# Attention pass: the rescaling exponent of the running sums, split over VectorE, GpSimd and ScalarE

A Trainium2 kernel in raw Bass, reviewed for correctness before it was run.

## The reference

~~~python
import numpy as np
import jax
import jax.numpy as jnp
def _softmax(x, axis=-1):
    return jax.nn.softmax(x, axis=axis)
def _gelu(x):
    return jax.nn.gelu(x, approximate=True)
def _silu(x):
    return jax.nn.silu(x)
def _sigmoid(x):
    return jax.nn.sigmoid(x)
def _layernorm(x, axis=-1, eps=1e-05):
    m = jnp.mean(x, axis=axis, keepdims=True)
    v = jnp.var(x, axis=axis, keepdims=True)
    return (x - m) / jnp.sqrt(v + eps)
def _scatter_add(tgt, idx, src, axis=0):
    return tgt.at[idx].add(src)
def _segment_sum(src, seg, n):
    return jax.ops.segment_sum(src, seg, n)
kernel_name = 'mk_gnn_resnorm_d4_gnn_r16_f676d5'
def setup_inputs(seed: int=0):
    np.random.seed(seed)
    _w = jnp.asarray
    def _rec_inputs():
        import jax
        import jax.numpy as jnp
        _gk = jax.random.key(seed)
        x = -0.0009044 + 1 * jax.random.normal(jax.random.fold_in(_gk, 1), (6250, 16), jnp.float32)
        src = jax.random.randint(jax.random.fold_in(_gk, 2), (200000,), 0, 6250, jnp.int32)
        dst = jnp.minimum((6250 * jax.random.uniform(jax.random.fold_in(_gk, 3), (200000,)) ** 2.0).astype(jnp.int32), 99999)
        _o = jnp.argsort(dst, stable=True)
        src = src[_o]
        dst = dst[_o]
        edge_attr_16 = -3.57403e-05 + 0.999761 * jax.random.normal(jax.random.fold_in(_gk, 12), (200000, 16), jnp.float32)
        edge_weight = -0.000107899 + 1.00008 * jax.random.normal(jax.random.fold_in(_gk, 14), (200000,), jnp.float32)
        edge_weight1 = jax.random.uniform(jax.random.fold_in(_gk, 15), (200000, 1), jnp.float32, 0.0, 1)
        return (x, src, dst, edge_attr_16, edge_weight, edge_weight1)
    x, src, dst, edge_attr_16, edge_weight, edge_weight1 = _rec_inputs()
    def _L0_gnn_setup():
        import jax, jax.numpy as jnp
        import numpy as np
        N_NODES = 6250
        N_EDGES = 200000
        D_FEAT = 16
        key = jax.random.key(seed)
        k1, k2, k3, k4 = jax.random.split(key, 4)
        x = jax.random.normal(k1, (N_NODES, D_FEAT), dtype=jnp.float32)
        edge_weight = jax.random.normal(k2, (N_EDGES,), dtype=jnp.float32)
        src = jax.random.randint(k3, (N_EDGES,), 0, N_NODES, dtype=jnp.int64)
        dst = jax.random.randint(k4, (N_EDGES,), 0, N_NODES, dtype=jnp.int64)
        return {'x': x, 'edge_weight': edge_weight, 'src': src, 'dst': dst}
    _L0_gnn_all = _L0_gnn_setup()
    _L0_gnn_in = {k: v for k, v in _L0_gnn_all.items() if k in ()}
    del _L0_gnn_all
    def _L1_gnn_setup():
        import jax, jax.numpy as jnp
        import numpy as np
        N_NODES = 1875
        N_EDGES = 18750
        IN_FEATS = 16
        OUT_FEATS = 16
        EDGE_DIM = 16
        key = jax.random.key(seed)
        ks = jax.random.split(key, 8)
        feat = jax.random.normal(ks[0], (N_NODES, IN_FEATS), dtype=jnp.float32)
        efeat = jax.random.normal(ks[1], (N_EDGES, EDGE_DIM), dtype=jnp.float32)
        W_msg = jax.random.normal(ks[2], (EDGE_DIM, IN_FEATS * OUT_FEATS), dtype=jnp.float32) * 0.1
        b_msg = jnp.zeros((IN_FEATS * OUT_FEATS,), dtype=jnp.float32)
        W_attn = jax.random.normal(ks[3], (EDGE_DIM, IN_FEATS * OUT_FEATS), dtype=jnp.float32) * 0.1
        b_attn = jnp.zeros((IN_FEATS * OUT_FEATS,), dtype=jnp.float32)
        src = jax.random.randint(ks[4], (N_EDGES,), 0, N_NODES, dtype=jnp.int32)
        dst = jax.random.randint(ks[5], (N_EDGES,), 0, N_NODES, dtype=jnp.int32)
        return {'feat': feat, 'efeat': efeat, 'W_msg': W_msg, 'b_msg': b_msg, 'W_attn': W_attn, 'b_attn': b_attn, 'src': src, 'dst': dst}
    _L1_gnn_all = _L1_gnn_setup()
    _L1_gnn_in = {k: v for k, v in _L1_gnn_all.items() if k in ('W_msg', 'b_msg', 'W_attn', 'b_attn')}
    del _L1_gnn_all
    def _L2_gnn_setup():
        import jax, jax.numpy as jnp
        import numpy as np
        N_NODES = 12500
        N_RAND_EDGES = 400000
        D = 16
        key = jax.random.key(seed)
        k1, k2, k3, k4, k5, k6 = jax.random.split(key, 6)
        inputs = jax.random.normal(k1, (N_NODES, D), dtype=jnp.float32)
        src_r = jax.random.randint(k2, (N_RAND_EDGES,), 0, N_NODES, dtype=jnp.int32)
        dst_r = jax.random.randint(k3, (N_RAND_EDGES,), 0, N_NODES, dtype=jnp.int32)
        loop = jnp.arange(N_NODES, dtype=jnp.int32)
        src = jnp.concatenate([src_r, loop])
        dst = jnp.concatenate([dst_r, loop])
        E = src.shape[0]
        timestamp = jax.random.uniform(k4, (E, 1), dtype=jnp.float32)
        W = jax.random.normal(k5, (D, D), dtype=jnp.float32) * (1.0 / np.sqrt(D))
        b = jax.random.normal(k6, (D,), dtype=jnp.float32) * 0.01
        return {'inputs': inputs, 'timestamp': timestamp, 'W': W, 'b': b, 'src': src, 'dst': dst}
    _L2_gnn_all = _L2_gnn_setup()
    _L2_gnn_in = {k: v for k, v in _L2_gnn_all.items() if k in ('W', 'b')}
    del _L2_gnn_all
    def _L3_gnn_setup():
        import jax, jax.numpy as jnp
        import numpy as np
        N_NODES = 12500
        N_EDGES = 200000
        F_IN = 16
        N_CLASSES = 16
        def _gin_conv(x, src, dst, eps, wa, ba, wb, bb, n_nodes):
            agg = jax.ops.segment_sum(x[src], dst, num_segments=n_nodes)
            h = (1.0 + eps) * x + agg
            h = jax.nn.relu(h @ wa + ba) @ wb + bb
            return h
        key = jax.random.key(seed)
        ks = jax.random.split(key, 8)
        s = 1.0 / np.sqrt(F_IN)
        return {'x': jax.random.normal(ks[0], (N_NODES, F_IN), dtype=jnp.float32), 'edge_index': jax.random.randint(ks[1], (2, N_EDGES), 0, N_NODES, dtype=jnp.int32), 'eps1': jnp.zeros((), dtype=jnp.float32), 'w1a': jax.random.normal(ks[2], (F_IN, 16), dtype=jnp.float32) * s, 'b1a': jnp.zeros((16,), dtype=jnp.float32), 'w1b': jax.random.normal(ks[3], (16, 16), dtype=jnp.float32) * 0.25, 'b1b': jnp.zeros((16,), dtype=jnp.float32), 'eps2': jnp.zeros((), dtype=jnp.float32), 'w2a': jax.random.normal(ks[4], (16, N_CLASSES), dtype=jnp.float32) * 0.25, 'b2a': jnp.zeros((N_CLASSES,), dtype=jnp.float32), 'w2b': jax.random.normal(ks[5], (N_CLASSES, N_CLASSES), dtype=jnp.float32) * 0.25, 'b2b': jnp.zeros((N_CLASSES,), dtype=jnp.float32)}
    _L3_gnn_all = _L3_gnn_setup()
    _L3_gnn_in = {k: v for k, v in _L3_gnn_all.items() if k in ('eps1', 'w1a', 'b1a', 'w1b', 'b1b', 'eps2', 'w2a', 'b2a', 'w2b', 'b2b')}
    del _L3_gnn_all
    return {'x': x, 'src': src, 'dst': dst, 'edge_attr_16': edge_attr_16, 'edge_weight': edge_weight, 'edge_weight1': edge_weight1, 'L1_gnn_W_msg': _L1_gnn_in['W_msg'], 'L1_gnn_b_msg': _L1_gnn_in['b_msg'], 'L1_gnn_W_attn': _L1_gnn_in['W_attn'], 'L1_gnn_b_attn': _L1_gnn_in['b_attn'], 'L2_gnn_W': _L2_gnn_in['W'], 'L2_gnn_b': _L2_gnn_in['b'], 'L3_gnn_eps1': _L3_gnn_in['eps1'], 'L3_gnn_w1a': _L3_gnn_in['w1a'], 'L3_gnn_b1a': _L3_gnn_in['b1a'], 'L3_gnn_w1b': _L3_gnn_in['w1b'], 'L3_gnn_b1b': _L3_gnn_in['b1b'], 'L3_gnn_eps2': _L3_gnn_in['eps2'], 'L3_gnn_w2a': _L3_gnn_in['w2a'], 'L3_gnn_b2a': _L3_gnn_in['b2a'], 'L3_gnn_w2b': _L3_gnn_in['w2b'], 'L3_gnn_b2b': _L3_gnn_in['b2b']}
def reference(x, src, dst, edge_attr_16, edge_weight, edge_weight1, L1_gnn_W_msg, L1_gnn_b_msg, L1_gnn_W_attn, L1_gnn_b_attn, L2_gnn_W, L2_gnn_b, L3_gnn_eps1, L3_gnn_w1a, L3_gnn_b1a, L3_gnn_w1b, L3_gnn_b1b, L3_gnn_eps2, L3_gnn_w2a, L3_gnn_b2a, L3_gnn_w2b, L3_gnn_b2b):
    import jax
    import jax.numpy as jnp
    def _L0_gnn_ref(x, edge_weight, src, dst):
        import jax, jax.numpy as jnp
        import numpy as np
        N_NODES = 6250
        N_EDGES = 200000
        D_FEAT = 16
        m = jnp.tanh(x[src] * edge_weight[:, None])
        return jax.ops.segment_sum(m, dst, num_segments=x.shape[0])
    def _L1_gnn_ref(feat, efeat, W_msg, b_msg, W_attn, b_attn, src, dst):
        import jax, jax.numpy as jnp
        import numpy as np
        N_NODES = 1875
        N_EDGES = 18750
        IN_FEATS = 16
        OUT_FEATS = 16
        EDGE_DIM = 16
        N, in_f = feat.shape
        E = efeat.shape[0]
        w_m = (efeat @ W_msg + b_msg).reshape(E, in_f, -1)
        w_a = (efeat @ W_attn + b_attn).reshape(E, in_f, -1)
        h_src = feat[src][:, :, None]
        e1 = w_m * h_src
        e2 = w_a * h_src
        seg_max = jax.ops.segment_max(e2, dst, num_segments=N)
        ex = jnp.exp(e2 - seg_max[dst])
        denom = jax.ops.segment_sum(ex, dst, num_segments=N)
        attn = ex / denom[dst]
        ft = jax.ops.segment_sum(e1 * attn, dst, num_segments=N)
        return ft.sum(axis=1)
    def _L2_gnn_ref(inputs, timestamp, W, b, src, dst):
        import jax, jax.numpy as jnp
        import numpy as np
        N_NODES = 12500
        N_RAND_EDGES = 400000
        D = 16
        msg = inputs[src] * timestamp
        h = jax.ops.segment_max(msg, dst, num_segments=inputs.shape[0])
        return h @ W.T + b
    def _L3_gnn_ref(x, edge_index, eps1, w1a, b1a, w1b, b1b, eps2, w2a, b2a, w2b, b2b):
        import jax, jax.numpy as jnp
        import numpy as np
        N_NODES = 12500
        N_EDGES = 200000
        F_IN = 16
        N_CLASSES = 16
        def _gin_conv(x, src, dst, eps, wa, ba, wb, bb, n_nodes):
            agg = jax.ops.segment_sum(x[src], dst, num_segments=n_nodes)
            h = (1.0 + eps) * x + agg
            h = jax.nn.relu(h @ wa + ba) @ wb + bb
            return h
        src, dst = (edge_index[0], edge_index[1])
        n = x.shape[0]
        h = jax.nn.relu(_gin_conv(x, src, dst, eps1, w1a, b1a, w1b, b1b, n))
        h = _gin_conv(h, src, dst, eps2, w2a, b2a, w2b, b2b, n)
        return jax.nn.log_softmax(h, axis=1)
    edge_index = jnp.stack([src, dst])
    x = _layernorm(x + _L0_gnn_ref(x, edge_weight, src, dst), axis=-1)
    x = _layernorm(x + _L1_gnn_ref(x, edge_attr_16, L1_gnn_W_msg, L1_gnn_b_msg, L1_gnn_W_attn, L1_gnn_b_attn, src, dst), axis=-1)
    x = _layernorm(x + _L2_gnn_ref(x, edge_weight1, L2_gnn_W, L2_gnn_b, src, dst), axis=-1)
    x = _layernorm(x + _L3_gnn_ref(x, edge_index, L3_gnn_eps1, L3_gnn_w1a, L3_gnn_b1a, L3_gnn_w1b, L3_gnn_b1b, L3_gnn_eps2, L3_gnn_w2a, L3_gnn_b2a, L3_gnn_w2b, L3_gnn_b2b), axis=-1)
    return x
_drawn_inputs = setup_inputs
def setup_inputs(seed=0):
    import zlib
    import numpy as np
    out = dict(_drawn_inputs(seed))
    spreads = {'L1_gnn_b_msg': (0.0, 0.435),
     'L1_gnn_b_attn': (0.0, 0.418),
     'L3_gnn_b1a': (0.0, 0.8),
     'L3_gnn_b1b': (0.0, 0.8),
     'L3_gnn_b2a': (0.0, 0.8),
     'L3_gnn_b2b': (0.0, 0.8)}
    factors = {'edge_attr_16': 4.527, 'edge_weight1': 6.697, 'L2_gnn_b': 8.0}
    for name, (base, spread) in spreads.items():
        noise = np.random.default_rng([zlib.crc32(name.encode()), seed]).standard_normal(out[name].shape)
        drawn = base * np.exp(spread * noise) if base else spread * noise
        out[name] = jnp.asarray(drawn.astype(out[name].dtype))
    for name, factor in factors.items():
        out[name] = (out[name] * factor).astype(out[name].dtype)
    return out
~~~

## The kernel before

This version passed the check below.

Parts that the change does not touch are left out, as marked.

~~~python
import concourse.bass as bass
from concourse import mybir
from contextlib import ExitStack
P = 128
N, E, D = 6250, 200000, 16
U = 28
R = 18
OWN = 12
A = U - R
G = 4
K = -(-E // (P * 2 * U)) * 2 * U
NB = -(-(N + 1) // P)
NN = P * NB
NG = K // U
AG = K // G
SL = (NB + 1) // 2
NS = 2 * SL
DD = D * D
TW = 2 * DD
BIG = 1e38
OOB = float(1 << 20)
POISON = 1e30
TINY = 1e-30
EPS = 1e-5
DC = 7
Q = 7
QW = Q * D
DW = DC * D
NCH = NB // DC
PB = 4
F = D + 1
FROM = (0, 6, 10)
NEW = (0, 6, 12, D)
CF = 6
CW = CF * F
HG = G // 2
NEXP = 3
assert NB % 2 == 1 and SL < NG // 2 and NB % DC == 0 and K % (2 * G) == 0 and NG % 2 == 0 and 2 * G == 8
CONT, BOTH, CONT_NEG, BOTH_NEG = range(4)
assert NB == Q * Q and PB * QW <= 512 and OWN == 3 * PB and (R - OWN) % 2 == 0 and R - OWN <= 2 * PB and K % DW == 0
FP = mybir.dt.float32
BF = mybir.dt.bfloat16
HF = mybir.dt.float16
I32 = mybir.dt.int32
ALU = mybir.AluOpType
ACT = mybir.ActivationFunctionType
AX = mybir.AxisListType
def gnn_program(nc, x, src_in, dst_in, ew_in, ew1_in, ef_in, att_w, ident, dense_w, biases, eps, out):
    es = ExitStack()
    def sb(name, shape, dt=FP):
        return es.enter_context(nc.sbuf_tensor(name, shape, dt))
    def sem(name):
        return es.enter_context(nc.semaphore(name))
    def ring(name):
        return [sem(f"{name}_{i}") for i in range(2)]
    def dram(name, shape):
        return nc.dram_tensor(name, shape, FP).ap()
    with es:
# ... lines 59 to 62 left out
        quot_tab = nc.dram_tensor("quot_tab", (K, P), HF).ap()
        src = nc.dram_tensor("src_sorted", (P, K), I32).ap()
        dst = nc.dram_tensor("dst_sorted", (P + 2, K), I32).ap()
# ... lines 66 to 121 left out
        amax_room = sb("amax_room", [P, 2 * DC * DD])
        amax = amax_room[:, 0:2 * G * DD].rearrange("p (a g c) -> p a g c", a=2, g=G)
        spare = sb("spare", [P, (DC - 1) * DD])
        smax = spare[:, 0:G * DD].rearrange("p (g c) -> p g c", g=G)
        egap = spare[:, G * DD:(G + 1) * DD]
        vT = spare[:, 0:NCH * P].rearrange("p (c q) -> p c q", q=P)
        diag = spare[:, NCH * P:(NCH + 3) * P].rearrange("p (a q) -> p a q", q=P)
# ... lines 129 to 149 left out
        SW = DC * 2 * DD
# ... lines 151 to 161 left out
        bd = sb("bd", [P, 5, DW])
        bias = sb("bias", [P, 5, D])
        epsb = sb("epsb", [P, 2])
        st1 = sb("st1", [P, NB])
# ... lines 166 to 168 left out
        ps = es.enter_context(nc.psum_tensor("ps", [P, 8, 512], FP))
# ... lines 170 to 173 left out
        SH = (R - OWN) // 2
# ... lines 175 to 203 left out
        s_rows = sem("s_rows")
        s_pidx = ring("s_pidx")
        s_slice = ring("s_slice")
        s_pool = sem("s_pool")
        s_sp = sem("s_sp")
# ... lines 209 to 221 left out
        s_dtr = sem("s_dtr")
        s_dcp = sem("s_dcp")
        s_dmm = sem("s_dmm")
        s_asked = sem("s_asked")
        s_acted = sem("s_acted")
        s_ln = sem("s_ln")
        s_out = sem("s_out")
        s_sidx = sem("s_sidx")
        s_wts = sem("s_wts")
        s_share = sem("s_share")
        NARROW = ("idx", "quot", "hot", "pick", "read", "got", "mul", "act", "run", "put")
        narrow = {k: ring(f"n_{k}") for k in NARROW}
        a_idx = ring("a_idx")
        a_ef = ring("a_ef")
        a_got = ring("a_got")
        a_z = ring("a_z")
        a_tr = ring("a_tr")
        a_trs = ring("a_trs")
        a_mm = ring("a_mm")
        a_d = ring("a_d")
        a_exp = ring("a_exp")
        a_w = ring("a_w")
        a_sum = ring("a_sum")
        a_gap = ring("a_gap")
        a_ring = ring("a_ring")
        a_keep = ring("a_keep")
        a_put = ring("a_put")
        a_top = sem("a_top")
        HALF = NG // 2
        AHALF = AG // 2
        block = es.enter_context(nc.Block())
        @block.sync
        def _(sp):
            def narrow_pass(n):
                q, done = narrow, n * HALF
                table = run_tab[n].rearrange("(p k) c -> p (k c)", p=P)
                def load_quot(g, s):
                    sp.dma_start(quot[:, s, :], quot_tab.rearrange("k q -> (k q)")[bass.ds((g * U + A) * P, R * P)]
                                 .partition_broadcast(P)).then_inc(q["quot"][s], 16)
                def round_(j, more_first, more_second):
                    for s in range(2):
                        sp.wait_ge(q["run"][s], done + j + 1)
                        sp.sem_inc(s_sp, 1)
                        sp.dma_start(table[:, bass.ds((2 * j + s) * (U * D), U * D)],
                                     run[:, s].rearrange("p u c -> p (u c)")).then_inc(q["put"][s], 16)
                        if (more_first, more_second)[s]:
                            sp.wait_ge(q["hot"][1 - s], done + j + 1 + s)
                            sp.sem_inc(s_sp, 1)
                            load_quot(2 * j + 3 + s, 1 - s)
# ... lines 271 to 279 left out
                with sp.Fori(0, HALF - 2) as j:
                    round_(j, True, True)
                round_(HALF - 2, True, False)
                round_(HALF - 1, False, False)
            def put_feat(i, tile):
                sp.wait_ge(s_feat, i)
                sp.dma_start(feat[i].rearrange("(p b) c -> p (b c)", p=P),
                             tile[:].rearrange("p b c -> p (b c)")).then_inc(s_feats, 16)
            def attention_moves(features):
# ... lines 289 to 303 left out
                def put_top(j, s):
                    sp.wait_ge(a_d[s], 2 * j + 2)
                    sp.sem_inc(s_sp, 1)
                    sp.dma_start(tops[:, bass.ds((2 * j + s) * DD, DD)], smax[:, 0, :]).then_inc(a_top, 16)
                def round_(j, more):
                    for s in range(2):
# ... lines 310 to 317 left out
                put_top(0, 0)
                with sp.Fori(0, AHALF - 2) as j:
                    round_(j, True)
                round_(AHALF - 2, False)
                put_states(AHALF - 1, 0)
                put_top(AHALF - 1, 1)
                put_states(AHALF - 1, 1)
            def sort():
                with sp.Fori(1, P + 1) as r:
# ... lines 327 to 366 left out
            sp.wait_ge(s_out, 16)
        @block.gpsimd
        def _(pool):
            def rows_at(ap):
                return bass.IndirectOffsetOnAxis(ap=ap, axis=0)
            def gather(dest, table, idx):
                return pool.indirect_dma_start(dest, None, table, rows_at(idx))
            def scatter(table, idx, source, **kw):
                return pool.indirect_dma_start(table, rows_at(idx), source, None, **kw)
            def narrow_pass(n, table):
                q, done = narrow, n * HALF
# ... lines 378 to 393 left out
                if n == 0:
                    round_(0, True, True)
                    with pool.Fori(1, SL) as j:
                        round_(j, False, True)
                    with pool.Fori(SL, HALF) as j:
                        round_(j, False, False)
                else:
                    with pool.Fori(0, HALF) as j:
                        round_(j, False, False)
                if n == 0:
                    pool.wait_ge(s_idxr, 1)
                for s in range(2):
                    pool.wait_ge(q["put"][s], 16 * (done + HALF))
                fixes = 2 * n if n == 0 else 2 * n + 5
                gather(lead[:], run_tab[n], fidx[:, 0:1]).then_inc(s_fixed, 16)
                pool.wait_ge(s_lead, n + (1 if n == 0 else 2))
                scatter(run_tab[n], fidx[:, 0:1], lead2[:]).then_inc(s_fixed, 16)
                pool.wait_ge(s_fixed, 16 * (fixes + 2))
                for b in range(NB):
                    gather(got[:, b, :], run_tab[n], endi[:, b:b + 1]).then_inc(s_node[n], 16)
            def attention():
                def fetch(j, s, first):
                    pool.wait_ge(a_idx[s], 16 * (j + 1))
                    if not first:
                        pool.wait_ge(a_z[s], j)
                    pool.sem_inc(s_pool, 1)
                    for k in range(G):
                        gather(hsrc[:, s, k, :], feat[1], aidx[:, s, k:k + 1]).then_inc(a_got[s], 16)
                def outer(j, s, first):
                    pool.wait_ge(a_ef[s], 16 * (j + 1))
                    pool.wait_ge(a_got[s], (j + 1) * (16 * G))
                    if not first:
                        pool.wait_ge(a_tr[s], j * G)
                        pool.wait_ge(a_gap[s], j)
                    nc.gpsimd.tensor_tensor(z[:, s].rearrange("p g (i f) -> p g i f", f=F),
                                            efs[:, s].rearrange("p (g f) -> p g f", f=F).unsqueeze(2).to_broadcast([P, G, D, F]),
                                            hsrc[:, s].unsqueeze(3).to_broadcast([P, G, D, F]), ALU.mult).then_inc(a_z[s], 1)
                fetch(0, 0, True)
                fetch(0, 1, True)
                outer(0, 0, True)
                fetch(1, 0, False)
                outer(0, 1, True)
                fetch(1, 1, False)
                with pool.Fori(1, AHALF - 1) as j:
                    for s in range(2):
                        outer(j, s, False)
                        fetch(j + 1, s, False)
                for s in range(2):
                    outer(AHALF - 1, s, False)
                for s in range(2):
                    pool.wait_ge(a_put[s], 32 * AHALF)
                pool.wait_ge(a_top, 16 * AG)
                pool.wait_ge(s_tail, 2)
                for t in range(2):
                    gather(st[:, 0, 0, t * DD:(t + 1) * DD], state_tab[t], fidx[:, 0:1]).then_inc(s_fixed, 16)
                gather(smax[:, 0, :], top_tab, fidx[:, 1:2]).then_inc(s_fixed, 16)
                pool.wait_ge(s_lead, 2)
                for t in range(2):
                    scatter(state_tab[t], fidx[:, 0:1], st[:, 0, 1, t * DD:(t + 1) * DD]).then_inc(s_fixed, 16)
                pool.wait_ge(s_fixed, 16 * 7)
                for c in range(NCH):
                    if c >= len(nodes):
                        pool.wait_ge(s_attu, c - len(nodes) + 1)
                        pool.sem_inc(s_pool, 1)
                    for b in range(DC):
                        for t in range(2):
                            gather(nodes[c % len(nodes)][:, b, t, :], state_tab[t],
                                   endi[:, c * DC + b:c * DC + b + 1]).then_inc(s_att[c], 16)
            def one(table):
                return table.rearrange("p (k c) -> (p k) c", c=1)
            def sort():
                pool.iota(loweri[:], [[1, P]], base=0, channel_multiplier=-1).then_inc(q_place, 1)
                pool.wait_ge(q_placed, 16)
                with pool.Fori(0, K) as k:
# ... lines 468 to 476 left out
                    scatter(ef.rearrange("p (k c) -> (p k) c", c=F), spot[:, 0:1], rec[:, 2:2 + F]).then_inc(q_put[2], 16)
                    scatter(place_tab, spot[:, 2:3], tcol[:, 3:4], bounds_check=NN - 1, oob_is_err=False).then_inc(q_put[2], 16)
                    for i in range(3):
                        pool.wait_ge(q_put[i], k * 32 + 32)
# ... lines 481 to 503 left out
        def _(act):
# ... lines 505 to 514 left out
            def load_lists(src, dst, signal):
                act.dma_start(dsti, dst[1:P + 1, :]).then_inc(signal, 16)
                for c, (r, k) in enumerate(((0, K - 1), (0, 0), (2, 0))):
                    act.dma_start(edgei[:, c:c + 1], dst[r:r + P, k:k + 1], allow_slow_non_contiguous=True).then_inc(signal, 16)
                act.dma_start(srci, src).then_inc(signal, 16)
            load_lists(src_in, dst_in, s_list)
# ... lines 521 to 524 left out
            for i in range(5):
                act.dma_start(bias[:, i, :], biases[i].partition_broadcast(P)).then_inc(s_const, 16)
            act.wait_ge(s_copy, 16 * 4)
            act.wait_ge(s_flag, 1)
# ... lines 529 to 550 left out
            def index_pass(n):
                for s in range(2):
                    next_indices(s, s)
                with act.Fori(0, HALF - 1) as j:
                    index_round(n, j)
            def tanh_round(j, more=True):
                for s in range(2):
                    if more:
                        act.wait_ge(q["got"][s], (j + 1) * (16 * A))
                        next_indices(2 * j + 2 + s, s)
                    act.wait_ge(q["mul"][s], j + 1)
                    nc.scalar.activation(val[:, s], val[:, s], ACT.Tanh).then_inc(q["act"][s], 1)
            act.wait_ge(s_sidx, 16)
            for s in range(2):
                next_indices(s, s)
            with act.Fori(0, HALF - 1) as j:
                tanh_round(j)
            tanh_round(HALF - 1, False)
            asked(st3[:], st2[:], ACT.Sqrt)
            def turned(j, s, k):
                act.wait_ge(a_tr[s], j * G + k + 1)
                nc.scalar.activation(zT[0:CW, 3 * k:3 * k + 3, :],
                                     ps[0:CW, s * G + k, 0:3 * P].rearrange("p (c q) -> p c q", q=P), ACT.Copy).then_inc(a_trs[s], 1)
            def weights(j, s, piece):
                lo, hi = ((HG, G), (0, HG))[piece]
                act.wait_ge(a_d[s], 2 * j + piece + 1)
                nc.scalar.activation(ebuf[:, lo:hi, :], logits[s][:, lo:hi, :], ACT.Exp)
                nc.scalar.activation(logits[s][:, lo:hi, :], logits[s][:, lo:hi, :], ACT.Exp).then_inc(a_exp[s], 1)
                if piece:
                    nc.scalar.activation(egap, egap, ACT.Exp).then_inc(a_exp[s], 1)
            def maxima_mask(j, s):
                nc.scalar.activation(aring[:, s, 0], neg[:, bass.ds((2 * j + s) * G, G)], ACT.Copy).then_inc(a_ring[s], 1)
            def sums_mask(j, s):
                nc.scalar.activation(aring[:, s, 1], keep[:, bass.ds((2 * j + s) * G, G)], ACT.Copy).then_inc(a_keep[s], 1)
            def group(j, s):
                b, jb = 1 - s, j - 1 + s
                maxima_mask(j, s)
                for k in range(G):
                    if k == G - 1:
                        weights(jb, b, 0)
                    turned(j, s, k)
                weights(jb, b, 1)
                sums_mask(j, s)
            maxima_mask(0, 0)
            for k in range(G):
                turned(0, 0, k)
            sums_mask(0, 0)
            group(0, 1)
            with act.Fori(1, AHALF) as j:
                for s in range(2):
                    group(j, s)
            for piece in range(2):
                weights(AHALF - 1, 1, piece)
            asked(ab[:], ab[:], ACT.Exp)
            asked(fixw, fixw, ACT.Exp)
            for c in range(NCH):
                acted[0] += 1
                act.wait_ge(s_asked, acted[0])
                nc.scalar.activation(recip[:, c % 2], nodes[c % len(nodes)][:, :, 0, :], ACT.Ln).then_inc(s_ln, 1)
                act.wait_ge(s_ln, c + 1)
                nc.scalar.activation(recip[:, c % 2], recip[:, c % 2], ACT.Exp, scale=-1.0).then_inc(s_acted, 1)
            asked(st3[:], st2[:], ACT.Sqrt)
            index_pass(1)
            dense(0)
            asked(st3[:], st2[:], ACT.Sqrt)
            for n in (2, 3):
                index_pass(n)
                dense(2 * n - 3)
                dense(2 * n - 2)
            asked(nu[:], nt[:], ACT.Exp)
            asked(st2[:], st1[:], ACT.Ln)
            asked(st3[:], st2[:], ACT.Sqrt)
        @block.tensor
        def _(pe):
            def carry(i, tails):
# ... lines 626 to 636 left out
            def dense(i, w, v):
# ... lines 638 to 643 left out
                for c in range(NCH):
                    last = nc.tensor.matmul(ps[:, 2 + c // PB, (c % PB) * DW:(c % PB + 1) * DW], vT[0:DW, c, :], bd[0:DW, w, :],
                                            start=True, stop=True)
                last.then_inc(s_dmm, 1)
            def narrow_pass(n):
# ... lines 649 to 667 left out
                if n == 0:
                    for s in range(2):
                        fetch(0, s, True)
                with pe.Fori(1 if n == 0 else 0, HALF) as j:
                    for s in range(2):
                        fetch(j, s, False)
            pe.wait_ge(s_const, 16 * 9)
            pe.wait_ge(s_zero, 3)
            pe.wait_ge(s_part, 1)
            nc.tensor.matmul(ps[:, 5, 0:1], ones[:], fcol[:, 4:5], start=True, stop=True).then_inc(s_total, 1)
            pe.wait_ge(s_flag, 1)
            unsorted = pe.value_load(flag[0:1, 0:1], min_val=0, max_val=P * K)
            with pe.If(unsorted > 0):
                with pe.Fori(0, K) as k:
                    pe.wait_ge(q_diag, k + 1)
                    nc.tensor.matmul(ps[:, 5, 0:P], ones[:], diag[:, 0, :], start=True, stop=True).then_inc(q_all, 1)
            pe.end_ifs()
            pe.wait_ge(s_quot, 1)
# ... lines 686 to 688 left out
            pe.wait_ge(s_diag, 1)
            nc.tensor.matmul(ps[:, 4, 0:3 * P], ones[:], diag[:].rearrange("p a q -> p (a q)"), start=True, stop=True).then_inc(s_rows, 1)
            tail = [run[:, 1, U - 1, :]]
            narrow_pass(0)
# ... lines 693 to 702 left out
            def product(j, s, k):
                pe.wait_ge(a_trs[s], j * G + k + 1)
                for c in range(3):
                    n = NEW[c + 1] - NEW[c]
                    last = nc.tensor.matmul(ps[:, s * G + k, :].rearrange("p (t i o) -> p i t o", t=2, o=D)[:, NEW[c]:NEW[c + 1]],
                                            zT[0:CW, 3 * k + c, :],
                                            wsb[0:CW, c, 0:n * 2 * D].rearrange("p (i t o) -> p i t o", t=2, o=D),
                                            start=True, stop=True)
                last.then_inc(a_mm[s], 1)
            def group(j, s, first):
                for k in range(G):
                    turn(j, s, k, first)
# ... lines 715 to 717 left out
            for s in range(2):
                group(0, s, True)
            with pe.Fori(1, AHALF) as j:
                for s in range(2):
                    group(j, s, False)
            carry(1, [st[:, 1, G - 1, c * P:(c + 1) * P] for c in range(4)] + [amax[:, 1, G - 1, c * P:(c + 1) * P] for c in range(2)])
            narrow_pass(1)
            carry(2, tail)
# ... lines 726 to 735 left out
        def _(dve):
# ... lines 737 to 858 left out
            link(v.tensor_copy(rows[:, 0:2, :], ps[:, 4, P:3 * P].rearrange("p (a q) -> p a q", q=P)))
            link(v.tensor_scalar(rows[:, 2:4, :], rows[:, 0:2, :], 1.0, BIG, ALU.subtract, ALU.mult))
            link(tt(compared, frow[:].unsqueeze(1).to_broadcast([P, NS, P]),
                    nid[:, 0:NS].unsqueeze(2).to_broadcast([P, NS, P]), ALU.is_le))
            link(v.tensor_reduce(pidx[:], compared, AX.X, ALU.add))
            link(v.tensor_scalar(pidx[:], pidx[:], 1.0, None, ALU.max))
            def next_slice(g, s):
                v.tensor_copy(pring[:, s:s + 1], pidx[:, bass.ds(g, 1)]).then_inc(s_pidx[s], 1)
# ... lines 867 to 871 left out
            link(v.memset(keep[:, 0:1], 0.0))
            link(v.tensor_scalar(neg, keep, 1.0, BIG, ALU.subtract, ALU.mult))
            link(v.tensor_scalar(junk[:], dstf[:, 1:K + 1], first, 0.0, ALU.is_equal, ALU.add, accum_out=fcol[:, 2:3]))
            link(tt(fidx[:, 0:1], fcol[:, 2:3], nid[:, NS:NS + 1], ALU.add))
# ... lines 876 to 878 left out
            def narrow_pass(n):
# ... lines 880 to 889 left out
                def pick(j, s):
# ... lines 891 to 901 left out
                    hold(v.tensor_reduce(msg[:, s, A:U, :], picked.rearrange("p r q c -> p r c q"), AX.X, ALU.add))
                def round_(j, more, first, slice_=False, next_=False):
                    loop_start()
                    for s in range(2):
# ... lines 906 to 919 left out
                        for c in range(D):
                            last = v.tensor_tensor_scan(run[:, s, :, c], mring[:, s, :], values[:, s, :, c], run[:, 1 - s, U - 1, c:c + 1],
                                                        ALU.add if most else ALU.mult, ALU.max if most else ALU.add)
                        last.then_inc(q["run"][s], 1)
                        dve.wait_ge(q["run"][s], done + j + 1)
# ... lines 925 to 934 left out
                if n == 0:
                    round_(0, True, True, True, True)
                    with dve.Fori(1, SL - 1) as j:
                        round_(j, True, False, True, True)
                    round_(SL - 1, True, False, True)
                    with dve.Fori(SL, HALF - 1) as j:
                        round_(j, True, False)
                else:
                    with dve.Fori(0, HALF - 1) as j:
                        round_(j, True, False)
                round_(HALF - 1, False, False)
                if n == 0:
                    link(v.tensor_scalar(endf[:], pidx[:], -1.0, float(K), ALU.add, ALU.mult))
                    link(tt(endf[:], endf[:], cle[:], ALU.add))
                    link(tt(full[:], endf[:, 0:NB], endf[:, 1:NS], ALU.is_lt))
                    link(v.tensor_scalar(st1[:], node_id, float(N), None, ALU.is_ge))
                    link(tt(full[:], full[:], st1[:], ALU.max))
                    v.tensor_scalar(endi[:], endf[:, 1:NS], -1.0, 0.0, ALU.add, ALU.max).then_inc(s_idxr, 1)
                i = 0 if n == 0 else n + 1
                v.memset(tailT[:, 0:1], -BIG if most else 0.0).then_inc(s_tail, 1)
                dve.wait_ge(s_turn, i + 1)
                link(tt(tailT[:, 1:P], ps[0:D, 0, 0:P - 1], rows[0:D, CONT_NEG if most else CONT, 1:P], ALU.add if most else ALU.mult))
                v.tensor_tensor_scan(carryT[:], rows[0:D, BOTH_NEG if most else BOTH, :], tailT[:], 0.0,
                                     ALU.add if most else ALU.mult, ALU.max if most else ALU.add).then_inc(s_car, 1)
                dve.wait_ge(s_back, i + 1)
                dve.wait_ge(s_fixed, 16 * (2 * i + (1 if i == 0 else 4)))
                tt(lead2[:], lead[:], ps[:, 2, 0:D], ALU.max if most else ALU.add).then_inc(s_lead, 1)
                dve.wait_ge(s_node[n], 16 * NB)
            def layer_norm(dest, source):
                link(v.tensor_reduce(st1[:], source[:], AX.X, ALU.add))
                link(v.tensor_scalar(st1[:], st1[:], 1.0 / D, None, ALU.mult))
                link(tt(nt[:], source[:], wide(st1[:]), ALU.subtract))
                link(tt(nu[:], nt[:], nt[:], ALU.mult))
                link(v.tensor_reduce(st2[:], nu[:], AX.X, ALU.add))
                ask(v.tensor_scalar(st2[:], st2[:], 1.0 / D, EPS, ALU.mult, ALU.add))
                link(v.reciprocal(st3[:], st3[:]))
                return tt(dest[:], nt[:], wide(st3[:]), ALU.mult)
            def attention():
                link(v.memset(amax[:, 1, G - 1, :], 0.0))
                link(v.memset(st[:, 1, G - 1, 0:2 * DD], 0.0))
                def mark(ins):
                    looped[0] += 1
                    ins.then_inc(s_loop, 1)
                    return looped[0]
                def need(count):
                    dve.wait_ge(s_loop, count)
                def products(j, s, n):
                    dve.wait_ge(a_mm[s], j * G + n)
                def running_max(s, k):
                    return mark(v.scalar_tensor_tensor(amax[:, s, k, :], amax[:, 1 - s, G - 1, :] if k == 0 else amax[:, s, k - 1, :],
                                                       aring[:, s, 0, k:k + 1], logits[s][:, k, :], ALU.add, ALU.max))
                def segment_max(s, k):
                    return mark(v.scalar_tensor_tensor(smax[:, k, :], amax[:, s, G - 1, :] if k == G - 2 else smax[:, k + 1, :],
                                                       aring[:, s, 0, k + 1:k + 2], amax[:, s, k, :], ALU.add, ALU.max))
                def differences(s, lo, hi):
                    top = amax[:, s, lo:hi, :] if lo == G - 1 else smax[:, lo:hi, :]
                    return tt(logits[s][:, lo:hi, :], logits[s][:, lo:hi, :], top, ALU.subtract)
                def gap(s):
                    return v.scalar_tensor_tensor(egap, amax[:, 1 - s, G - 1, :], aring[:, s, 0, 0:1], smax[:, 0, :],
                                                  ALU.add, ALU.subtract).then_inc(a_gap[s], 1)
                def weighted(j, s, piece):
                    lo, hi = ((HG, G), (0, HG))[piece]
                    dve.wait_ge(a_exp[s], j * NEXP + piece + 1)
                    return tt(msgs[s][:, lo:hi, :], msgs[s][:, lo:hi, :], ebuf[:, lo:hi, :], ALU.mult).then_inc(a_w[s], 1)
                def rescaled(j, s):
                    dve.wait_ge(a_exp[s], j * NEXP + 3)
                    return mark(tt(stt[:], st[:, 1 - s, G - 1, 0:2 * DD].rearrange("p (t c) -> p t c", t=2),
                                   egap.unsqueeze(1).to_broadcast([P, 2, DD]), ALU.mult))
                def running_sum(j, s, k):
                    bank = ps[:, s * G + k, :]
                    if k == 0:
                        out = tt(st[:, s, 0, :], stt[:].rearrange("p t c -> p (t c)"), bank, ALU.add)
                    else:
                        dve.wait_ge(a_sum[s], j * G + k)
                        out = v.scalar_tensor_tensor(st[:, s, k, :], st[:, s, k - 1, :], aring[:, s, 1, k:k + 1], bank,
                                                     ALU.mult, ALU.add)
                    out.then_inc(a_sum[s], 1)
                def step(j, s, again, put_before):
                    b, jb = 1 - s, j - 1 + s
                    weighted(jb, b, 0)
                    dve.wait_ge(a_ring[s], j + 1)
                    products(j, s, 1)
                    m = running_max(s, 0)
                    products(j, s, HG)
                    need(m)
                    m = running_max(s, 1)
                    weighted(jb, b, 1)
                    products(j, s, HG + 1)
                    need(m)
                    m = running_max(s, 2)
                    products(j, s, G)
                    if again:
                        dve.wait_ge(a_sum[s], j * G)
                    r = rescaled(jb, b)
                    need(m)
                    m = running_max(s, 3)
                    if put_before:
                        dve.wait_ge(a_put[b], 32 * jb)
                    dve.wait_ge(a_w[b], 2 * jb + 2)
                    need(r)
                    running_sum(jb, b, 0)
                    dve.wait_ge(a_keep[b], jb + 1)
                    need(m)
                    m = segment_max(s, 2)
                    running_sum(jb, b, 1)
                    differences(s, 3, 4)
                    running_sum(jb, b, 2)
                    need(m)
                    m = segment_max(s, 1)
                    running_sum(jb, b, 3)
                    dve.wait_ge(a_top, 16 * (2 * j + s))
                    need(m)
                    differences(s, 2, 3).then_inc(a_d[s], 1)
                    m = segment_max(s, 0)
                    differences(s, 1, 2)
                    need(m)
                    gap(s)
                    differences(s, 0, 1).then_inc(a_d[s], 1)
                loop_start()
                dve.wait_ge(a_ring[0], 1)
                dve.wait_ge(a_mm[0], G)
                for k in range(G):
                    need(running_max(0, k))
                differences(0, 3, 4)
                for k in range(G - 2, -1, -1):
                    need(segment_max(0, k))
                differences(0, 2, 3).then_inc(a_d[0], 1)
                gap(0)
                differences(0, 0, 2).then_inc(a_d[0], 1)
                dve.wait_ge(a_d[0], 2)
                step(0, 1, False, False)
                step(1, 0, True, False)
                with dve.Fori(1, AHALF - 1) as j:
                    loop_start()
                    step(j, 1, True, True)
                    step(j + 1, 0, True, True)
                loop_start()
                step(AHALF - 1, 1, True, True)
                loop_start()
                for piece in range(2):
                    weighted(AHALF - 1, 1, piece)
                need(rescaled(AHALF - 1, 1))
                dve.wait_ge(a_put[1], 32 * (AHALF - 1))
                dve.wait_ge(a_w[1], 2 * AHALF)
                dve.wait_ge(a_keep[1], AHALF)
                for k in range(G):
                    running_sum(AHALF - 1, 1, k)
                dve.wait_ge(a_sum[1], AHALF * G)
                for half in range(2):
                    link(v.memset(tT[:, 4 + half, 0:1], -BIG))
                v.memset(tT[:, 0:4, 0:1], 0.0).then_inc(s_tail, 1)
                dve.wait_ge(s_turn, 2)
                link(v.tensor_copy(tT[:, 0:4, 1:P], ps[:, 0, :].rearrange("p (c q) -> p c q", q=P)[:, :, 0:P - 1]))
                for half in range(2):
                    m, c = tT[:, 4 + half, :], cT[:, 4 + half, :]
                    link(tt(m[:, 1:P], ps[:, 1, half * P:half * P + P - 1], rows[:, CONT_NEG, 1:P], ALU.add))
                    link(v.tensor_tensor_scan(c, rows[:, BOTH_NEG, :], m, 0.0, ALU.add, ALU.max))
                    link(v.memset(ab[:, half, 0, 0:1], 0.0))
                    link(tt(ab[:, half, 0, 1:P], rows[:, BOTH_NEG, 1:P], c[:, 0:P - 1], ALU.add))
                    link(tt(ab[:, half, 0, 1:P], ab[:, half, 0, 1:P], c[:, 1:P], ALU.subtract))
                    last = tt(ab[:, half, 1, :], m, c, ALU.subtract)
                    if half == 0:
                        link(last)
# ... lines 1098 to 1104 left out
                mine, done, w = st[:, 0, 0, :], st[:, 0, 1, :], fixw
                top, most = smax[:, 0, :], smax[:, 1, :]
                theirs = stt[:].rearrange("p t c -> p (t c)")
                link(tt(most, top, ps[:, 3, 0:DD], ALU.max))
                link(tt(w[:, 0, :], top, most, ALU.subtract))
                ask(tt(w[:, 1, :], ps[:, 3, 0:DD], most, ALU.subtract))
                for t in range(2):
                    part = slice(t * DD, (t + 1) * DD)
# ... lines 1113 to 1117 left out
                def sums(c):
                    dve.wait_ge(s_att[c], 32 * DC)
                    b = nodes[c % len(nodes)][:, :, 0, :]
                    v.tensor_scalar(b, b, TINY, None, ALU.max).then_inc(s_asked, 1)
                sums(0)
                for c in range(NCH):
# ... lines 1124 to 1137 left out
            def dense(dest, ins, b, relu):
# ... lines 1139 to 1141 left out
                for half, (lo, hi) in enumerate(((0, PB * DC), (PB * DC, NB))):
                    link(tt(dest[:, lo:hi, :], ps[:, 2 + half, 0:(hi - lo) * D].rearrange("p (b c) -> p b c", c=D),
                            bias[:, b, :].unsqueeze(1).to_broadcast([P, hi - lo, D]), ALU.add))
                if relu:
                    link(v.tensor_scalar(dest[:], dest[:], 0.0, None, ALU.max))
            narrow_pass(0)
            link(tt(got[:], got[:], wide(full[:]), ALU.mult))
# ... lines 1149 to 1156 left out
            narrow_pass(1)
            dense(got, tt(nt[:], got[:], wide(full[:]), ALU.mult), 0, False)
            link(tt(got[:], got[:], xb[:], ALU.add))
            link(layer_norm(xa, got))
# ... lines 1161 to 1165 left out
            for i, (own, dest) in enumerate(((xa, xb), (xb, got))):
# ... lines 1167 to 1171 left out
                link(v.scalar_tensor_tensor(nt[:], own[:], epsb[:, i:i + 1], nt[:], ALU.mult, ALU.add))
                dense(got, tt(nt[:], nt[:], wide(st1[:]), ALU.mult), 1 + 2 * i, True)
                dense(dest, v.tensor_copy(nt[:], got[:]), 2 + 2 * i, i == 0)
                if i == 0:
# ... lines 1176 to 1179 left out
                    split(xb)
            link(v.tensor_reduce(st1[:], got[:], AX.X, ALU.max))
            ask(tt(nt[:], got[:], wide(st1[:]), ALU.subtract))
            ask(v.tensor_reduce(st1[:], nu[:], AX.X, ALU.add))
            link(tt(nt[:], nt[:], wide(st2[:]), ALU.subtract))
            link(v.tensor_scalar(st1[:], bad[:], -1.0, 1.0, ALU.mult, ALU.add))
            link(tt(xa[:], xa[:], wide(st1[:]), ALU.mult))
# ... lines 1187 to 1191 left out
def kernel(x, src, dst, edge_attr_16, edge_weight, edge_weight1, L1_gnn_W_msg, L1_gnn_b_msg, L1_gnn_W_attn,
# ... lines 1193 to 1217 left out
    args = [nc.dram_tensor(f"in_{k}", v.shape, mybir.dt.from_np(v.dtype), kind="ExternalInput").ap() for k, v in arrays.items()]
    out = nc.dram_tensor("out", (NN, D), FP, kind="ExternalOutput").ap()
# ... lines 1220 to 1223 left out
~~~

## The change

The attention loop rescales its running sums by exp(previous maximum + mask − new segment maximum). This version takes that three-term expression off VectorE. VectorE produces only the first segment maximum, GpSimd subtracts it from the previous group's last running maximum, and ScalarE adds the mask as the bias of the Exp it already ran. A new semaphore pair, `a_fall`, carries the result from GpSimd to ScalarE, and ScalarE waits for its own last read of the mask before writing the next one.

~~~diff
--- before.py
+++ after.py
@@ -242,8 +242,9 @@
         a_exp = ring("a_exp")
         a_w = ring("a_w")
         a_sum = ring("a_sum")
         a_gap = ring("a_gap")
+        a_fall = ring("a_fall")
         a_ring = ring("a_ring")
         a_keep = ring("a_keep")
         a_put = ring("a_put")
         a_top = sem("a_top")
@@ -423,24 +424,30 @@
                     pool.wait_ge(a_ef[s], 16 * (j + 1))
                     pool.wait_ge(a_got[s], (j + 1) * (16 * G))
                     if not first:
                         pool.wait_ge(a_tr[s], j * G)
-                        pool.wait_ge(a_gap[s], j)
                     nc.gpsimd.tensor_tensor(z[:, s].rearrange("p g (i f) -> p g i f", f=F),
                                             efs[:, s].rearrange("p (g f) -> p g f", f=F).unsqueeze(2).to_broadcast([P, G, D, F]),
                                             hsrc[:, s].unsqueeze(3).to_broadcast([P, G, D, F]), ALU.mult).then_inc(a_z[s], 1)
+                def fall(j, s):
+                    pool.wait_ge(a_gap[s], j + 1)
+                    nc.gpsimd.tensor_tensor(egap, amax[:, 1 - s, G - 1, :], smax[:, 0, :], ALU.subtract).then_inc(a_fall[s], 1)
                 fetch(0, 0, True)
                 fetch(0, 1, True)
                 outer(0, 0, True)
                 fetch(1, 0, False)
                 outer(0, 1, True)
                 fetch(1, 1, False)
                 with pool.Fori(1, AHALF - 1) as j:
                     for s in range(2):
+                        fall(j - 1, s)
                         outer(j, s, False)
                         fetch(j + 1, s, False)
                 for s in range(2):
+                    fall(AHALF - 2, s)
                     outer(AHALF - 1, s, False)
+                for s in range(2):
+                    fall(AHALF - 1, s)
                 for s in range(2):
                     pool.wait_ge(a_put[s], 32 * AHALF)
                 pool.wait_ge(a_top, 16 * AG)
                 pool.wait_ge(s_tail, 2)
@@ -576,15 +583,18 @@
                 act.wait_ge(a_d[s], 2 * j + piece + 1)
                 nc.scalar.activation(ebuf[:, lo:hi, :], logits[s][:, lo:hi, :], ACT.Exp)
                 nc.scalar.activation(logits[s][:, lo:hi, :], logits[s][:, lo:hi, :], ACT.Exp).then_inc(a_exp[s], 1)
                 if piece:
-                    nc.scalar.activation(egap, egap, ACT.Exp).then_inc(a_exp[s], 1)
+                    act.wait_ge(a_fall[s], j + 1)
+                    nc.scalar.activation(egap, egap, ACT.Exp, bias=aring[:, s, 0, 0:1]).then_inc(a_exp[s], 1)
             def maxima_mask(j, s):
                 nc.scalar.activation(aring[:, s, 0], neg[:, bass.ds((2 * j + s) * G, G)], ACT.Copy).then_inc(a_ring[s], 1)
             def sums_mask(j, s):
                 nc.scalar.activation(aring[:, s, 1], keep[:, bass.ds((2 * j + s) * G, G)], ACT.Copy).then_inc(a_keep[s], 1)
-            def group(j, s):
+            def group(j, s, again):
                 b, jb = 1 - s, j - 1 + s
+                if again:
+                    act.wait_ge(a_exp[s], j * NEXP)
                 maxima_mask(j, s)
                 for k in range(G):
                     if k == G - 1:
                         weights(jb, b, 0)
@@ -594,12 +604,12 @@
             maxima_mask(0, 0)
             for k in range(G):
                 turned(0, 0, k)
             sums_mask(0, 0)
-            group(0, 1)
+            group(0, 1, False)
             with act.Fori(1, AHALF) as j:
                 for s in range(2):
-                    group(j, s)
+                    group(j, s, True)
             for piece in range(2):
                 weights(AHALF - 1, 1, piece)
             asked(ab[:], ab[:], ACT.Exp)
             asked(fixw, fixw, ACT.Exp)
@@ -982,17 +992,17 @@
                     dve.wait_ge(a_mm[s], j * G + n)
                 def running_max(s, k):
                     return mark(v.scalar_tensor_tensor(amax[:, s, k, :], amax[:, 1 - s, G - 1, :] if k == 0 else amax[:, s, k - 1, :],
                                                        aring[:, s, 0, k:k + 1], logits[s][:, k, :], ALU.add, ALU.max))
+                def first_maximum(s):
+                    v.scalar_tensor_tensor(smax[:, 0, :], smax[:, 1, :], aring[:, s, 0, 1:2], amax[:, s, 0, :],
+                                           ALU.add, ALU.max).then_inc(a_gap[s], 1)
                 def segment_max(s, k):
                     return mark(v.scalar_tensor_tensor(smax[:, k, :], amax[:, s, G - 1, :] if k == G - 2 else smax[:, k + 1, :],
                                                        aring[:, s, 0, k + 1:k + 2], amax[:, s, k, :], ALU.add, ALU.max))
                 def differences(s, lo, hi):
                     top = amax[:, s, lo:hi, :] if lo == G - 1 else smax[:, lo:hi, :]
                     return tt(logits[s][:, lo:hi, :], logits[s][:, lo:hi, :], top, ALU.subtract)
-                def gap(s):
-                    return v.scalar_tensor_tensor(egap, amax[:, 1 - s, G - 1, :], aring[:, s, 0, 0:1], smax[:, 0, :],
-                                                  ALU.add, ALU.subtract).then_inc(a_gap[s], 1)
                 def weighted(j, s, piece):
                     lo, hi = ((HG, G), (0, HG))[piece]
                     dve.wait_ge(a_exp[s], j * NEXP + piece + 1)
                     return tt(msgs[s][:, lo:hi, :], msgs[s][:, lo:hi, :], ebuf[:, lo:hi, :], ALU.mult).then_inc(a_w[s], 1)
@@ -1044,23 +1054,23 @@
                     running_sum(jb, b, 3)
                     dve.wait_ge(a_top, 16 * (2 * j + s))
                     need(m)
                     differences(s, 2, 3).then_inc(a_d[s], 1)
-                    m = segment_max(s, 0)
+                    first_maximum(s)
                     differences(s, 1, 2)
-                    need(m)
-                    gap(s)
+                    dve.wait_ge(a_gap[s], j + 1)
                     differences(s, 0, 1).then_inc(a_d[s], 1)
                 loop_start()
                 dve.wait_ge(a_ring[0], 1)
                 dve.wait_ge(a_mm[0], G)
                 for k in range(G):
                     need(running_max(0, k))
                 differences(0, 3, 4)
-                for k in range(G - 2, -1, -1):
+                for k in range(G - 2, 0, -1):
                     need(segment_max(0, k))
+                first_maximum(0)
                 differences(0, 2, 3).then_inc(a_d[0], 1)
-                gap(0)
+                dve.wait_ge(a_gap[0], 1)
                 differences(0, 0, 2).then_inc(a_d[0], 1)
                 dve.wait_ge(a_d[0], 2)
                 step(0, 1, False, False)
                 step(1, 0, True, False)
~~~

## The check

The check is the build for the chip, then a run in the instruction-level simulator with its race detector on. The run must end, and the outputs must be finite and agree with the reference within bounds. The ways it can end:

A. it passes
B. a data race: two accesses to the same memory (SBUF, PSUM or DRAM) that nothing orders, a PSUM bank conflict among them
C. a semaphore race: a wait that different increments can meet, or an increment or clear that is not ordered with a wait and can change what the wait sees
D. deadlock or hang: instructions wait on each other for ever, whether the build finds the cycle, the simulator stops, or the run times out
E. NaN or inf turns up in an output or on the way
F. wrong values: finite, but they differ from the reference by more than the check allows
G. a read of memory that was never written or still holds another tile's data, or an access out of bounds
H. the build refuses the kernel: no space, an operand or instruction that the hardware rules do not allow, or a check of the builder such as low-precision accumulation
I. the chip stops the program with an error

## The review, before the run

**`egap`, one buffer.** The writers are GpSimd `fall(j, s)` and then ScalarE's in-place Exp. The reader is VectorE `rescaled`.
- Pool to ACT: `act.wait_ge(a_fall[s], j + 1)`.
- ACT to DVE: `a_exp[s]` at `j * NEXP + 3`.
- Reuse: `fall(j, s)` waits for `a_gap[s]` at j+1, which `first_maximum` raises. That instruction is issued after `need(r)` in the same step, so the previous `rescaled` has finished reading. Safe.
- `egap` lies at columns 1024–1280 of `spare`, over part of `diag`. The early matmul on `diag` precedes VectorE's attention work, and `a_gap` passes that order on to Pool.

**Inputs of `fall`.** It reads `amax[:, 1 - s, G - 1, :]` and `smax[:, 0, :]`.
- The next step's `running_max(·, 0..2)` writes other slices.
- `running_max(·, 3)` overwrites the `amax` slice that was read, but it follows `rescaled(jb, b)`. That call's wait on `a_exp` lies behind `a_fall`.
- `smax[:, 0]` is next written by `first_maximum`, later in that step. It also follows `dve.wait_ge(a_top, 16 * (2 * j + s))`, which covers the `put_top` DMA.
- After the loop, the gather into `smax[:, 0]` waits for `s_tail` at 2, which follows the last `rescaled`.

**`first_maximum`.** It reads `smax[:, 1]` after `need(m)`. `differences(s, 0, 1)` waits for `a_gap[s]` at j+1, and the prologue waits for 1. The last `mark` of a step is now `segment_max(s, 1)`, which is also waited for, so `s_loop` is settled before `loop_start()`.

**`aring` as bias.**
- Read after write: ScalarE's mask raises `a_ring`, VectorE waits for it, then `a_gap`, Pool and `a_fall` lead back to ScalarE.
- Write after read: `act.wait_ge(a_exp[s], j * NEXP)` precedes `maxima_mask(j, s)`. Three increments per group make 3j after group j−1. `group(0, 1, False)` has no earlier reader.

**Counts.** `fall` covers 0..AHALF−3 in the loop, then AHALF−2, then AHALF−1, for each s. K = 1568, AG = 392 and AHALF = 196, so there are 196 increments each of `a_gap[s]` and `a_fall[s]`. The last waits are for 196. The wait removed from `outer(j, s)` is subsumed by `fall(j - 1, s)` in front of it, which waits for the same value j.

**Deadlock, the place that deserves the least trust.** Running sums of (j, s) now need Pool to reach `fall(j, s)`.
- `fall(j, 0)` stands behind `fetch(j+1, 1)`. `fall(j, 1)` stands behind `outer(j+1, 0)` and `fetch(j+2, 0)`.
- SP must therefore issue the index load for (j+1, 1) before it blocks on the states of (j, 0). It must issue the load for (j+2, 0) before blocking on the states of (j, 1).
- The body of SP's `round_` is left out. However, `more` is true up to round AHALF−3 and false at AHALF−2, which fits round j loading indices for j+2 in the turn of each s. Both conditions then hold.
- Among the compute engines the chain advances: `fall(j-2, 1)`, Exp in `group(j-1, 0)`, `rescaled` in `step(j-1, 0)`, `fall(j-1, 0)`. Each waits, directly or through `first_maximum`, for the one before it.

**Numerics.** The old form was (prev + neg) − top; the new one is (prev − top) + neg. With neg = 0 it is the same value, at most 0. With neg = −1e38 it stays finite and Exp gives 0. The Trainium skill's "ScalarE: Activation LUTs" gives func(scale·in + bias) with a per-partition bias operand, so the split is legal. `amax[:, 1, G - 1]` is set to 0 before its first read.

**Legality.** `fall` touches SBUF only, in plain [128, 256] views, so GpSimd's lack of a PSUM port (the skill's "GPSIMD Engine Reference") does not matter. Two more semaphores look affordable.

Chances: A 87%, B 4%, C 1%, D 4%, E 1%, F 1%, G 0.5%, H 1%, I 0.5%.
Forecast: A.

## The result

The version passed the check. It also gave the right result on a Trainium2 chip.

## An earlier try

An earlier version of this change failed with a data race:

~~~text
RaceCondition: Single-core race (core 0)
WRITE(aring) without proper synchronization with prior op READ(aring) which is Activation instruction #195, but this WRITE is only synchronized with Activation instructions through #184.
Prior Instruction I-2790 : ACT Activation wait:S[a_fall_0]>=1 out=[dt.float32@spare_set+1024:[[1536, 128], [1, 256]]] in=[dt.float32@spare_set+1024:[[1536, 128], [1, 256]], dt.float32@aring_set:[[16, 128], [1, 1]], 1, 0] func=ActivationFunctionType.Exp  update:S[a_exp_0]++1
Current Instruction I-2805 : ACT Activation out=[dt.float32@aring_set:[[16, 128], [1, 4]]] in=[dt.float32@resets_set:R[Activation_tmp_2803][[3136, 128], [1, 4]], 0, 1, 0] func=ActivationFunctionType.Copy  update:S[a_ring_0]++1
~~~

From that version to this one:

~~~diff
--- before.py
+++ after.py
@@ -584,35 +584,37 @@
                 nc.scalar.activation(ebuf[:, lo:hi, :], logits[s][:, lo:hi, :], ACT.Exp)
                 nc.scalar.activation(logits[s][:, lo:hi, :], logits[s][:, lo:hi, :], ACT.Exp).then_inc(a_exp[s], 1)
                 if piece:
                     act.wait_ge(a_fall[s], j + 1)
                     nc.scalar.activation(egap, egap, ACT.Exp, bias=aring[:, s, 0, 0:1]).then_inc(a_exp[s], 1)
             def maxima_mask(j, s):
                 nc.scalar.activation(aring[:, s, 0], neg[:, bass.ds((2 * j + s) * G, G)], ACT.Copy).then_inc(a_ring[s], 1)
             def sums_mask(j, s):
                 nc.scalar.activation(aring[:, s, 1], keep[:, bass.ds((2 * j + s) * G, G)], ACT.Copy).then_inc(a_keep[s], 1)
-            def group(j, s):
+            def group(j, s, again):
                 b, jb = 1 - s, j - 1 + s
+                if again:
+                    act.wait_ge(a_exp[s], j * NEXP)
                 maxima_mask(j, s)
                 for k in range(G):
                     if k == G - 1:
                         weights(jb, b, 0)
                     turned(j, s, k)
                 weights(jb, b, 1)
                 sums_mask(j, s)
             maxima_mask(0, 0)
             for k in range(G):
                 turned(0, 0, k)
             sums_mask(0, 0)
-            group(0, 1)
+            group(0, 1, False)
             with act.Fori(1, AHALF) as j:
                 for s in range(2):
-                    group(j, s)
+                    group(j, s, True)
             for piece in range(2):
                 weights(AHALF - 1, 1, piece)
             asked(ab[:], ab[:], ACT.Exp)
             asked(fixw, fixw, ACT.Exp)
             for c in range(NCH):
                 acted[0] += 1
                 act.wait_ge(s_asked, acted[0])
                 nc.scalar.activation(recip[:, c % 2], nodes[c % len(nodes)][:, :, 0, :], ACT.Ln).then_inc(s_ln, 1)
                 act.wait_ge(s_ln, c + 1)
~~~

## Which parts matter

Each of these was run through the same check:

- the change without its part at lines 442 to 580 (from `outer(AHALF - 1, s, False)`) of the kernel before: failed with a data race ("RaceCondition: Single-core race (core 0) / READ(spare) without proper synchronization with prior op WRITE(spare) which is Pool instruction #693, but this READ is only synchronized with Pool instructions through #688. / Prior Instruction I-1364 :  PL TensorTensor wait:S[a_gap_0]>=R[Pool_Pool_attention_fori_1358_i_snap_1361] out=[dt.float32@spare_set+1024:[[1536, 128], [1, 256]]] in=[dt.float32@amax_room_set+1792:[[3584, 128], [1, 256]], dt.float32@spare_set:[[1536, 128], [1, 256]]] op=AluOpType.subtract  update:S[a_fall_0]++1")

## Why

**The mask buffer `aring`.** The change gives it a new reader: `nc.scalar.activation(egap, egap, ACT.Exp, bias=aring[:, s, 0, 0:1])`. Its writer, `maxima_mask(j, s)`, is on the same engine. The earlier try had no wait between the two and failed with a race.

In that message the prior read waits for `S[a_fall_0]>=1`, which is j = 0, s = 0, issued in `group(0, 1)`. The write that raises `a_ring_0` with a register-held input is the mask of `group(j, 0)` in the loop. Both are ScalarE instructions, so queue order did not satisfy the detector. It counted the write as synchronized only through #184, while the read was #195.

The cure is `act.wait_ge(a_exp[s], j * NEXP)`. Each group raises `a_exp[s]` three times, and the third increment sits on the Exp that reads the mask. After group j−1 the value is 3j, so the wait includes that read.

The wait cannot block itself. The increments for (j−1, 0) are issued in `group(j - 1, 1)` and those for (j−1, 1) in `group(j, 0)`, both earlier in the queue. A value one lower would be met without the mask-reading Exp (not run). `group(0, 1, False)` follows no earlier mask write for s = 1.

**The buffer `egap`.** It has one slot for both parities. GpSimd writes it, ScalarE rewrites it in place, and VectorE reads it in `rescaled`.
- GpSimd to ScalarE: `act.wait_ge(a_fall[s], j + 1)`.
- ScalarE to VectorE: `dve.wait_ge(a_exp[s], j * NEXP + 3)`.
- Back to GpSimd: `need(r)` comes before `first_maximum(s)` in the step, and that instruction raises the `a_gap[s]` for which `fall` waits.

The run without the part at lines 442 to 580 drops the `a_fall` wait, the bias and the last two `fall` calls. It failed with a read of `spare` unordered against the GpSimd subtract into `spare_set+1024`, which is `egap`. The printed text does not name the reader. In code order the first candidate is ScalarE's Exp, and `rescaled` lies behind it. That part also holds the final falls, but the reported write uses a register-held wait, so it is a `fall` inside the loop. This points to the missing wait.

**The inputs of `fall`.** The old `gap` read `amax[:, 1 - s, G - 1, :]` on VectorE. Now GpSimd reads it, so VectorE's next write there needs a cross-engine order.
- In the next step, `r = rescaled(jb, b)` stands before `m = running_max(s, 3)`. Its wait on `a_exp` lies behind `a_fall`. Moving that maximum in front of `rescaled` would lose the order (not run).
- Until the last group, `smax[:, 0, :]` is next rewritten by the next `first_maximum`, later in that step. After the loop, a gather on the Pool queue writes it, behind `pool.wait_ge(s_tail, 2)`.

**Counts and progress.** With AHALF = 196, `fall` runs 196 times per parity: 0 to 193 in the loop, then 194, then 195. ScalarE's last wait is for 196. The wait removed from `outer(j, s)` is covered by `fall(j - 1, s)` just before it, for the same value j. The version ran to the end, so the new dependence of ScalarE on GpSimd closes no cycle.

**Numbers.** The sum is regrouped as (previous − top) + mask. With mask 0 nothing changes. With −1e38 the argument stays finite and Exp gives 0. The check and the chip agree.

**Not settled.** No run removed the other parts singly, such as `dve.wait_ge(a_gap[s], j + 1)`. No run shows whether the change saves time.

## On a chip

This version also gave the right result on a Trainium2 chip, so its values there are shown. Speed stays open: the Trainium skill's page "SBUF — State Buffer" says a VectorE instruction with two SBUF inputs contends with a GpSimd instruction that reads SBUF, and `fall` adds such reads to the loop. Whether the earlier try would have gone wrong on a chip is not shown.

## The review in hindsight

The forecast of A was right. The deciding step was the write-after-read line on `aring`: "`act.wait_ge(a_exp[s], j * NEXP)` precedes `maxima_mask(j, s)`. Three increments per group make 3j after group j−1." The earlier try, which lacked this wait, failed on just that pair. The chain "Pool to ACT: `act.wait_ge(a_fall[s], j + 1)`" is the other one that a run points to, though that run also dropped the bias and the last two `fall` calls.

The review gave least trust to a deadlock through SP's index loads, whose code is left out, and this version did not deadlock. Both failures shown, of other versions, are data races that involve the rewritten Exp line or its `a_fall` wait. It also listed the `aring` wait without saying why a wait between two ScalarE instructions is needed at all. That is the point a learner would most likely overlook.

## What to carry to other kernels

When an instruction gains an operand, list every later writer of that operand's buffer, those on the same engine included: in the earlier try, queue order on ScalarE did not satisfy the race detector. Put the wait on the increment carried by the reading instruction itself, and count increments per trip so that the value includes it. When a step of a chain moves to another engine, check these orders among others: the new producer must wait for its inputs and for the last reader of the slot it overwrites, the consumer must wait for the new producer, and whoever overwrites the inputs must stand behind something that waits for it.
